# A change to a kernel

A Trainium2 kernel in raw Bass. Each change is traced through the code before it is run; then its result is given, and at the end why.

## The inputs

The reference program's inputs, by name, type and shape:

~~~text
x: float32 [6250, 256]
src: int32 [100000]
dst: int32 [100000]
L0_gnn_W_self: float32 [256, 256]
L0_gnn_W_neigh: float32 [256, 256]
L0_gnn_b: float32 [256]
L0_ffn_gamma: float32 [256]
L0_ffn_beta: float32 [256]
L0_ffn_Wr: float32 [256, 8]
L0_ffn_br: float32 [8]
L0_ffn_W1: float32 [8, 256, 512]
L0_ffn_b1: float32 [8, 512]
L0_ffn_W2: float32 [8, 512, 256]
L0_ffn_b2: float32 [8, 256]
~~~

## The kernel

This version passes the check below. Parts that the changes do not touch are left out, as marked.

~~~python
from contextlib import ExitStack
import concourse.bass as bass
from concourse import mybir
P = 128
F32 = mybir.dt.float32
I32 = mybir.dt.int32
ALU = mybir.AluOpType
ACT = mybir.ActivationFunctionType
AX = mybir.AxisListType
EPS = 1e-5
GT = 4
# ... lines 12 to 17 stand in the diff
    NB = NP // P
    NT = src.shape[1]
    NG = NT // GT
    NI = NG // GS
    DK = D // P
    NE, _, H = w1.shape
    HK = H // P
    R = D + 2
    NJ = (2 * NP + NE * (P - 1)) // P
# ... lines 27 to 33 stand in the diff
        def sem(name):
            return ctx.enter_context(nc.semaphore(name))
        bank = [ctx.enter_context(nc.psum_tensor(f"bank{i}", [P, 512], F32)) for i in range(8)]
        res = sb("res", [P, NB, D])
        w2_sb = res[:, :, :].rearrange("p b d -> p (b d)")[:, 0:HK * NE * D].rearrange("p (k e d) -> p k e d", k=HK, e=NE)
# ... lines 39 to 43 left out
        agg = sb("agg", [P, NB + 1, R])
        ring = sb("ring", [P, GS * GT, R])
        pool_a = ring[:, :, :].rearrange("p a r -> p (a r)")
        onehot = sb("onehot", [P, GS, GT, P])
        onehot_flat = onehot[:, :, :, :].rearrange("p a b c -> p (a b c)")
# ... lines 49 to 53 left out
        gb_sb = sb("gb_sb", [P, 2, DK])
        ident = sb("ident", [P, P])
        upper = sb("upper", [P, P])
        ones = sb("ones", [P, P])
        zrow = sb("zrow", [P, 1, R])
# ... lines 59 to 69 stand in the diff
        in_first = sb("in_first", [P, NG])
        base_f = in_first[0:1, :]
        in_second = sb("in_second", [P, NG])
        n_missed = sb("n_missed", [P, 2])
        missed_i = sb("missed_i", [1, 1], I32)
        stats = sb("stats", [P, NB, 6])
        mv = sb("mv", [P, NB, 2])
        rstd = sb("rstd", [P, NB])
        nmr = sb("nmr", [P, NB])
        stage = [sb("stage", [P, D]), onehot_flat[:, 2 * D:3 * D]]
        stage_t = [onehot_flat[:, s * D:(s + 1) * D].rearrange("p (k t) -> p k t", k=DK) for s in range(2)]
        stage_f = sb("stage_f", [P, DK, P])
# ... lines 82 to 91 left out
        stats_flat = stats[:, :, :].rearrange("p b s -> p (b s)")
        v1 = stats_flat[:, 2 * NB:3 * NB]
        v2 = sb("v2", [P, NB])
        i1 = stats_flat[:, 3 * NB:4 * NB]
        p1 = sb("p1", [P, NB])
# ... lines 97 to 118 stand in the diff
        x_in = [sem(f"x_in{c}") for c in range(LC_N)]
        w2_in = sem("w2_in")
        w1_in = sem("w1_in")
        b2_in = sem("b2_in")
        consts = sem("consts")
        zeroed = sem("zeroed")
        agg_zero = sem("agg_zero")
        ring_ones = sem("ring_ones")
        var_ready = sem("var_ready")
        root_ready = sem("root_ready")
# ... lines 129 to 135 stand in the diff
        miss_bc = sem("miss_bc")
        miss_ready = sem("miss_ready")
        idx_ready = sem("idx_ready")
        gathered = [sem(f"gathered{q}") for q in range(GS)]
        hot_ready = sem("hot_ready")
        summed = [sem(f"summed{q}") for q in range(GS)]
        added = [sem(f"added{q}") for q in range(GS)]
        f_staged = sem("f_staged")
        f_turned = sem("f_turned")
        f_copied = sem("f_copied")
        f_product = sem("f_product")
# ... lines 147 to 150 left out
        m_sum = sem("m_sum")
# ... lines 152 to 154 left out
        n_turned = [sem(f"n_turned{s}") for s in range(2)]
        n_copied = [sem(f"n_copied{s}") for s in range(2)]
        n_product = [sem(f"n_product{s}") for s in range(2)]
        x1_ready = [sem(f"x1_ready{s}") for s in range(2)]
        st1_ready = sem("st1_ready")
        z_ready = sem("z_ready")
        st2_ready = sem("st2_ready")
        xn_ready = sem("xn_ready")
# ... lines 163 to 176 stand in the diff
        xt_ready = sem("xt_ready")
        h_done = sem("h_done")
        h_biased = sem("h_biased")
# ... lines 180 to 183 left out
        y_ready = sem("y_ready")
        y_free = sem("y_free")
        y_biased = sem("y_biased")
        y_added = sem("y_added")
        chain = sem("chain")
        gate = sem("gate")
        gate_pe = sem("gate_pe")
        gate_act = sem("gate_act")
        block = ctx.enter_context(nc.Block())
# ... lines 193 to 199 stand in the diff
            for c in range(LC_N):
                s = slice(c * LC, (c + 1) * LC)
                sp.dma_start(res[:, s, :], x_v[:, s, :]).then_inc(x_in[c], 16)
            sp.dma_start(src_sb[:, :], src).then_inc(src_in, 16)
            sp.dma_start(ws_sb[:, :, :], w_self.rearrange("(k p) n -> p k n", p=P)).then_inc(small_in, 16)
            sp.dma_start(wn_sb[:, :, :], w_neigh.rearrange("(k p) n -> p k n", p=P)).then_inc(small_in, 16)
            sp.dma_start(bg_sb[:, :], b_gnn).then_inc(small_in, 16)
            sp.dma_start(wr_sb[:, :, :], w_r.rearrange("(k p) n -> p k n", p=P)).then_inc(small_in, 16)
            sp.dma_start(br_sb[:, :], b_r.broadcast_to([P, NE])).then_inc(small_in, 16)
            sp.dma_start(gb_sb[:, 0, :], gamma).then_inc(small_in, 16)
            sp.dma_start(gb_sb[:, 1, :], beta).then_inc(small_in, 16)
            for c in range(LC_N):
# ... lines 212 to 222 stand in the diff
                sp.dma_start(w1_sb[:, k, :, :], w1[:, k * P:(k + 1) * P, :].rearrange("e p h -> p e h")).then_inc(w1_in, 16)
            sp.dma_start(b1_sb, b1.broadcast_to([P, NE * H]).rearrange("p (e h) -> p e h", e=NE)).then_inc(w1_in, 16)
            sp.wait_ge(deg_ready, 1)
            sp.dma_start(b2_sb, b2.broadcast_to([P, NE * D]).rearrange("p (e d) -> p e d", e=NE)).then_inc(b2_in, 16)
            sp.dma_start(out[NP:NP + P, :], zrow[:, 0, 0:D]).then_inc(x1_out, 16)
            sp.wait_ge(st1_ready, NB + 1)
            for c in range(LC_N):
                s = slice(c * LC, (c + 1) * LC)
                sp.dma_start(out_v[:, s, :], res[:, s, :]).then_inc(x1_out, 16)
            sp.wait_ge(z_ready, NB)
# ... lines 233 to 268 stand in the diff
                    pool.wait_ge(idx_ready, GS * i + q + 1)
                    pool.wait_ge(summed[q], i + 1)
                    pool.sem_inc(gate, 1)
                    for t in range(GT):
                        pool.indirect_dma_start(ring[:, q * GT + t, 0:D], None, table,
                                                bass.IndirectOffsetOnAxis(idx[:, q, t:t + 1], 0)).then_inc(gathered[q], 16)
            pool.wait_ge(miss_ready, 1)
            n_miss = pool.value_load(missed_i[0:1, 0:1], min_val=0, max_val=NT * P)
            for q in range(GS):
                pool.wait_ge(summed[q], NI + 1)
            with pool.If(n_miss > 0):
                with pool.Fori(0, NT) as t:
                    pool.wait_ge(m_sum, NB * t + 1)
                    pool.tensor_copy(idx[:, 0, 0:1], src_sb[:, bass.ds(t, 1)]).then_inc(m_idx, 1)
                    pool.wait_ge(m_idx, t + 1)
# ... lines 284 to 329 stand in the diff
                act.wait_ge(stats_ready, c + 1)
                for b in range(c * LC, (c + 1) * LC):
                    act.activation(feat[:, b, :], res[:, b, :], ACT.Identity, bias=nmr[:, b:b + 1],
                                   scale=rstd[:, b:b + 1]).then_inc(feat_ready, 1)
            act.wait_ge(feat_ready, NB)
            act.wait_ge(src_in, 16)
            with act.Fori(0, NI) as i:
                for q in range(GS):
                    act.wait_ge(summed[q], i + 1)
                    act.copy(idx[:, q, :], src_sb[:, bass.ds(i * GS * GT + q * GT, GT)]).then_inc(idx_ready, 1)
# ... lines 340 to 349 stand in the diff
                act.wait_ge(n_turned[s], n + 1)
                act.activation(stage[s][:, :], agg[:, bass.ds(b, 1), 0:D], ACT.Copy, scale=rstd[:, bass.ds(b, 1)]).then_inc(n_staged[s], 1)
            def mean_turned(n, s):
                act.wait_ge(n_turned[s], n + 2)
                act.wait_ge(n_product[s], n + 1)
                act.copy(stage_t[s], bank[s][:, 0:D].rearrange("p (k t) -> p k t", k=DK)).then_inc(n_copied[s], 1)
# ... lines 356 to 362 left out
            root(0, NB, LC_N + 1)
            act.wait_ge(st1_ready, NB + 1)
            with act.Fori(0, NB) as b:
                act.activation(agg[:, bass.ds(b, 1), 0:D], res[:, bass.ds(b, 1), :], ACT.Identity,
# ... lines 367 to 378 stand in the diff
            def hidden_turned(j):
                act.wait_ge(gt_done, j + 1)
                if not isinstance(j, int) or j > 0:
                    act.wait_ge(y_done, j)
                act.copy(ht, bank[2][:, :].rearrange("p (k t) -> p k t", k=HK)).then_inc(ht_ready, 1)
            gelu(0)
            hidden_turned(0)
            with act.Fori(1, NJ) as j:
                gelu(j)
# ... lines 388 to 394 stand in the diff
            pe.matmul(bank[6][:, 0:NG], ones[0:1, :], base_f, start=True, stop=True).then_inc(base_bc, 1)
            pe.wait_ge(miss_sum, 1)
            pe.matmul(bank[7][0:1, 0:1], n_missed[:, 0:1], ones[:, 0:1], start=True, stop=True).then_inc(miss_bc, 1)
            pe.wait_ge(small_in, 16 * 7)
            pe.wait_ge(ring_ones, 1)
            def turn(to, block):
                for k in range(DK):
                    last = pe.transpose(to[:, k * P:(k + 1) * P], block[:, k * P:(k + 1) * P], ident[:, :])
                return last
            with pe.Fori(0, NI) as i:
                for q in range(GS):
                    pe.wait_ge(hot_ready, GS * i + q + 1)
                    pe.wait_ge(gathered[q], 16 * GT * (i + 1))
                    pe.wait_ge(added[q], i + 1)
                    for t in range(GT):
                        last = pe.matmul(bank[q][:, 0:D + 1], onehot[:, q, t, :], ring[:, q * GT + t, 0:D + 1],
# ... lines 411 to 424 left out
            with pe.If(n_miss > 0):
                with pe.Fori(0, NT) as t:
                    pe.wait_ge(m_gathered, 16 * (t + 1))
                    pe.sem_inc(gate_pe, 1)
                    with pe.Fori(0, NB) as w:
                        pe.wait_ge(m_hot, NB * t + w + 1)
                        pe.wait_ge(m_add, NB * t + w + 1)
                        pe.matmul(bank[0][:, 0:D + 1], onehot[:, 0, 0, :], ring[:, 0, 0:D + 1],
                                  start=True, stop=True).then_inc(m_sum, 1)
# ... lines 434 to 442 stand in the diff
                                     start=(k == 0), stop=(k == DK - 1))
                last.then_inc(done[s], 1)
            for turns, products in (((n_staged, n_copied, n_turned), (n_copied, x1_ready, wn_sb, D, n_product)),
                                    ((r_staged, r_copied, r_turned), (r_copied, logit_ready, wr_sb, NE, r_product))):
# ... lines 447 to 450 left out
                    turn_block(i + 1, 0, *turns)
                    product(i, 1, *products)
                product(NB // 2, 0, *products)
# ... lines 454 to 460 stand in the diff
            def expert_of(j):
                return pe.value_load(expert_i[0:1, bass.ds(j, 1)], min_val=0, max_val=NE - 1)
            def turn_rows(j, n, s):
                pe.wait_ge(row_in[s], 16 * (n + 1))
# ... lines 465 to 472 stand in the diff
                for k in range(DK):
                    last = pe.matmul(bank[1][:, :], xt[s][:, k, :], w1_sb[:, k, bass.ds(e, 1), :], start=(k == 0), stop=(k == DK - 1))
                last.then_inc(h_done, 1)
            def turn_hidden(j):
                pe.wait_ge(gelu_done, j + 1)
                if not isinstance(j, int) or j > 0:
                    pe.wait_ge(ht_ready, j)
# ... lines 480 to 502 stand in the diff
                for s in range(XS):
# ... lines 504 to 514 stand in the diff
                dve.sem_inc(s, 1)
            links = [0]
            def link(ins):
                links[0] += 1
                ins.then_inc(chain, 1)
                dve.wait_ge(chain, links[0])
# ... lines 521 to 528 left out
            for c in range(LC_N):
                dve.wait_ge(x_in[c], 16)
                for b in range(c * LC, (c + 1) * LC):
                    last = dve.bn_stats(stats[:, b, :], res[:, b, :])
                link(last)
                for b in range(c * LC, (c + 1) * LC):
                    last = dve.bn_aggr(mv[:, b, :], stats[:, b, :])
                link(last)
                scale_and_shift(c * LC, (c + 1) * LC, c + 1).then_inc(stats_ready, 1)
            dve.wait_ge(base_bc, 1)
            dve.wait_ge(consts, 7)
            link(dve.tensor_copy(base_i[:, :], bank[6][:, 0:NG]))
            by_group = inside[:, :].rearrange("p (g t) -> p g t", t=GT)
# ... lines 542 to 559 stand in the diff
            link(dve.tensor_scalar(in_first[:, :], in_second[:, :], -1.0, 1.0, ALU.mult, ALU.add))
            dve.wait_ge(miss_bc, 1)
            dve.tensor_copy(missed_i[:, :], bank[7][0:1, 0:1]).then_inc(miss_ready, 1)
            dve.wait_ge(agg_zero, 1)
# ... lines 564 to 570 stand in the diff
                blk = dve.value_load(block_i[0:1, bass.ds(g, 1)], min_val=0, max_val=NB - 1)
                dve.wait_ge(summed[q], i + 2)
                if q:
                    dve.wait_ge(added[q - 1], i + 2)
                else:
                    dve.wait_ge(added[GS - 1], i + 1)
                for n, mask in ((0, in_first), (1, in_second)):
                    a = agg[:, bass.ds(blk + n, 1), 0:D + 1].rearrange("p o d -> p (o d)")
# ... lines 579 to 589 stand in the diff
                dve.tensor_tensor(r, r, bank[5][:, 0:D], ALU.add).then_inc(res_added, 1)
            n_miss = dve.value_load(missed_i[0:1, 0:1], min_val=0, max_val=NT * P)
            dve.wait_ge(added[GS - 1], NI + 1)
            with dve.If(n_miss > 0):
                with dve.Fori(0, NT) as t:
                    with dve.Fori(0, NB) as w:
                        dve.wait_ge(m_sum, NB * t + w + 1)
# ... lines 597 to 619 left out
            for b in range(NB):
                last = dve.bn_aggr(mv[:, b, :], stats[:, b, :])
            link(last)
            scale_and_shift(0, NB, LC_N + 1).then_inc(st1_ready, 1)
            with dve.Fori(0, NB) as b:
                dve.wait_ge(z_ready, b + 1)
                dve.bn_stats(stats[:, bass.ds(b, 1), :].rearrange("p o d -> p (o d)"),
                             agg[:, bass.ds(b, 1), 0:D].rearrange("p o d -> p (o d)")).then_inc(st2_ready, 1)
            dve.wait_ge(st2_ready, NB)
            for b in range(NB):
# ... lines 630 to 652 stand in the diff
            def over_e(t):
                return t.unsqueeze(2).broadcast_to([P, NB, NE])
            iota_e = iota[:, 0:NE].unsqueeze(1).broadcast_to([P, NB, NE])
# ... lines 656 to 666 left out
            link(dve.tensor_tensor(both, choice1, choice2, ALU.add))
            dve.tensor_tensor(v2[:, :], v2[:, :], v1, ALU.subtract).then_inc(chosen, 1)
            dve.wait_ge(chosen, 2)
            dve.tensor_scalar(v1, p2[:, :], 1.0, None, ALU.add).then_inc(chosen, 1)
# ... lines 671 to 676 stand in the diff
            for e in range(NE):
                last = dve.tensor_tensor_scan(incl[:, :, e], ones_b, total[:, :, e], 0.0, ALU.mult, ALU.add)
            link(last)
            link(dve.tensor_scalar(tiles_i[:, :], incl[:, NB - 1, :], float(P - 1), None, ALU.add))
# ... lines 681 to 685 left out
            link(dve.tensor_tensor(work, work, bank[6][:, 0:BE].rearrange("p (b e) -> p b e", e=NE), ALU.add))
            link(dve.scalar_tensor_tensor(out=work, in0=offset[:, :].unsqueeze(1).broadcast_to([P, NB, NE]), scalar=float(P),
                                          in1=work, op0=ALU.mult, op1=ALU.add))
            for k, choice in ((0, choice1), (1, choice2)):
# ... lines 690 to 704 stand in the diff
                return dve.value_load(expert_i[0:1, bass.ds(j, 1)], min_val=0, max_val=NE - 1)
            def rows_turned(j, s):
                dve.wait_ge(t_done, j + 1)
                for k in range(DK):
                    last = dve.tensor_scalar(xt[s][:, k, :], bank[0][:, k * P:(k + 1) * P], gb_sb[:, 0, k:k + 1],
                                             gb_sb[:, 1, k:k + 1], ALU.mult, ALU.add)
# ... lines 711 to 741 stand in the diff
                dve_step(j, j % XS)
            with dve.Fori(2, NJ // XS - 1) as i:
                for s in range(XS):
# ... lines 745 to 753 stand in the diff
    import concourse.bacc as bacc
    from concourse.bass_utils import run_bass_kernel_spmd
    n, d = x.shape
    lc = LC * P
# ... lines 758 to 782 left out
~~~

## The check

Each version is built for the chip and then run in the instruction-level simulator with its race detector on. The run must end, and the outputs must be finite and agree with the reference within bounds. A version can fail by a data race, a semaphore race, a deadlock, NaN or inf, wrong values, a read of memory that it has not written, or a refusal by the build. The simulator fills memory that was never written with NaN and refuses most reads of bytes that still belong to an earlier tile. The race detector takes semaphore waits and drains, with what follows from them, as order. Queue order serves between TensorE's matmuls and transposes, except in the row-tile case below; on another engine it does not order a compute instruction's write after an earlier compute instruction's read, whatever the distance. It also counts as data races, when nothing orders them, two engines on one PSUM bank and 32-partition quadrant, reads included; two matmuls from different row tiles of one tiling mode into one bank and quadrant; and two Pool instructions in which different Q7 cores both read or both write the same 16 partitions, the cores being counted from each operand's start partition. A wait on an engine's compute instruction covers its earlier compute instructions. Most reads of SBUF or PSUM bytes last written under another tensor's name are refused, padding included.

## Change 1, to the kernel above

~~~diff
--- before.py
+++ after.py
@@ -12,6 +12,7 @@
 GS = 4
 LC = 7
 XS = 3
+LM = 7
 LOWEST = -3.0e38
 def build(nc, x, src, dst, w_self, w_neigh, b_gnn, gamma, beta, w_r, b_r, w1, b1, w2, b2, out):
     NP, D = x.shape
@@ -27,7 +28,7 @@
     LC_N = NB // LC
     assert NB % LC == 0 and NG % GS == 0 and NI == NB and NJ % XS == 0 and NB * NE <= 512
     table = nc.dram_tensor("feature_table", [NP, D], F32, kind="Internal").ap()
-    slots = nc.dram_tensor("slot_rows", [NJ * P, R], F32, kind="Internal").ap()
+    rows_tab = nc.dram_tensor("expert_rows", [NP + P, R], F32, kind="Internal").ap()
     with ExitStack() as ctx:
         def sb(name, shape, dt=F32):
             return ctx.enter_context(nc.sbuf_tensor(name, shape, dt))
@@ -59,11 +60,13 @@
         iota = sb("iota", [P, P])
         iota_p = sb("iota_p", [P, 1])
         node_no = sb("node_no", [P, NB])
+        empty_no = sb("empty_no", [P, 1])
         src_sb = sb("src_sb", [P, NT], I32)
         idx = sb("idx", [P, GS, GT], I32)
         dst_i = sb("dst_i", [P, NT], I32)
         inside = sb("inside", [P, NT])
-        target = sb("target", [P, NT])
+        target_all = sb("target", [P, NT + GT])
+        target = target_all[:, 0:NT]
         missed = sb("missed", [P, NT])
         base_i = sb("base_i", [P, NG], I32)
         block_i = sb("block_i", [1, NG], I32)
@@ -97,22 +100,34 @@
         p2 = sb("p2", [P, NB])
         slot_f = stats_flat[:, 0:2 * NB].rearrange("p (k b) -> p k b", k=2)
         slot_i = sb("slot_i", [P, 2, NB], I32)
+        part_i = sb("part_i", [P, 2, NB], I32)
+        slot_row = stats_flat[:, 4 * NB:6 * NB]
+        slot_tile = in_second[:, 0:2 * NB]
+        signed_no = in_second[:, 2 * NB:4 * NB]
         tiles_i = sb("tiles_i", [P, NE], I32)
         tiles_f = sb("tiles_f", [P, NE])
         tiles_c = sb("tiles_c", [P, NE])
         offset = sb("offset", [P, NE])
         reach = onehot_flat[0:1, 0:NJ * NE].rearrange("p (j e) -> p j e", e=NE)
-        iota_j = sb("iota_j", [1, NJ])
         expert_f = in_first[0:1, 0:NJ]
+        hots = onehot_flat[:, 0:2 * LM * P].rearrange("p (s m c) -> p s m c", s=2, m=LM)
+        picks = pool_a[:, NE * D:NE * D + 2 * LM * NJ].rearrange("p (s m j) -> p s m j", s=2, m=LM)
+        of_slot = target[:, 0:NJ]
+        is_empty = target[:, NJ:2 * NJ]
+        of_choice = inside[:, 0:2 * NJ].rearrange("p (j k) -> p j k", k=2)
+        node_i = base_i[:, 0:NJ]
         b2_sb = pool_a[:, 0:NE * D].rearrange("p (e d) -> p e d", e=NE)
-        row = [agg[:, s, :] for s in range(XS)]
-        y_out = [agg[:, XS + s, 0:D] for s in range(XS)]
-        xt = [agg[:, 2 * XS + s, 0:D].rearrange("p (k t) -> p k t", k=DK) for s in range(XS)]
-        row_tail = [sb(f"row_tail{s}", [P, R - D]) for s in range(XS)]
+        behind = res[:, :, :].rearrange("p b d -> p (b d)")[:, HK * NE * D:]
+        row = [behind[:, s * R:(s + 1) * R] for s in range(XS)]
+        y_out = [behind[:, XS * R + s * D:XS * R + (s + 1) * D] for s in range(XS)]
+        xt = [behind[:, XS * (R + D) + s * D:XS * (R + D) + (s + 1) * D].rearrange("p (k t) -> p k t", k=DK) for s in range(XS)]
+        weight = [sb(f"weight{s}", [P, 2]) for s in range(XS)]
         row_id = [sb(f"row_id{s}", [P, 1], I32) for s in range(XS)]
+        add_id = [sb(f"add_id{s}", [P, 1], I32) for s in range(XS)]
         hid = pool_a[:, NE * D:NE * D + H]
         ht = pool_a[:, NE * D + H:NE * D + 2 * H].rearrange("p (k t) -> p k t", k=HK)
-        assert NE * D + 2 * H <= GS * GT * R and 3 * XS <= NB
+        assert NE * D + max(2 * H, 2 * LM * NJ) <= GS * GT * R and HK * NE * D + XS * (R + 2 * D) <= NB * D
+        assert 2 * NJ <= NT and (2 * NB) % (2 * LM) == 0 and NJ <= P
         small_in = sem("small_in")
         dst_in = sem("dst_in")
         src_in = sem("src_in")
@@ -129,7 +144,6 @@
         stats_ready = sem("stats_ready")
         feat_ready = sem("feat_ready")
         table_out = sem("table_out")
-        slots_zero = sem("slots_zero")
         base_ready = sem("base_ready")
         base_bc = sem("base_bc")
         miss_sum = sem("miss_sum")
@@ -163,14 +177,20 @@
         r_staged = [sem(f"r_staged{s}") for s in range(2)]
         r_turned = [sem(f"r_turned{s}") for s in range(2)]
         r_copied = [sem(f"r_copied{s}") for s in range(2)]
+        r_copied_act = [sem(f"r_copied_act{s}") for s in range(2)]
         r_product = [sem(f"r_product{s}") for s in range(2)]
         logit_ready = [sem(f"logit_ready{s}") for s in range(2)]
         x1_out = sem("x1_out")
         chosen = sem("chosen")
         counted = sem("counted")
-        plan_ready = sem("plan_ready")
-        scattered = sem("scattered")
-        p2_set = sem("p2_set")
+        rows_done = sem("rows_done")
+        rows_out = sem("rows_out")
+        picks_ready = [sem(f"picks_ready{s}") for s in range(2)]
+        picked = [sem(f"picked{s}") for s in range(2)]
+        lists_summed = sem("lists_summed")
+        lists_ready = sem("lists_ready")
+        id_set = sem("id_set")
+        weight_set = sem("weight_set")
         row_in = [sem(f"row_in{s}") for s in range(XS)]
         row_free = sem("row_free")
         t_done = sem("t_done")
@@ -193,7 +213,7 @@
         def rows(t):
             return t.rearrange("(b p) d -> p b d", p=P)
         x_v, table_v, out_v = rows(x), rows(table), rows(out[0:NP, :])
-        slots_v = slots.rearrange("(j p) r -> j p r", p=P)
+        rows_v = rows(rows_tab[0:NP, :])
         @block.sync
         def _(sp):
             sp.dma_start(dst_i[:, :], dst).then_inc(dst_in, 16)
@@ -212,11 +232,8 @@
                 s = slice(c * LC, (c + 1) * LC)
                 sp.wait_ge(feat_ready, (c + 1) * LC)
                 sp.dma_start(table_v[:, s, :], feat[:, s, :]).then_inc(table_out, 16)
-            sp.wait_ge(zeroed, 3)
-            NZ = NJ // 7
-            for c in range(7):
-                sp.dma_start(slots.rearrange("(c j p) r -> c p j r", p=P, c=7)[c],
-                             zrow[:, :, :].broadcast_to([P, NZ, R])).then_inc(slots_zero, 16)
+            sp.wait_ge(zeroed, 1)
+            sp.dma_start(rows_tab[NP:NP + P, :], zrow[:, 0, :]).then_inc(rows_out, 16)
             sp.wait_ge(f_staged, NB)
             sp.wait_ge(table_out, 16 * LC_N)
             for k in range(DK):
@@ -233,36 +250,26 @@
             sp.wait_ge(x1_out, 16 * (LC_N + 1))
             for k in range(HK):
                 sp.dma_start(w2_sb[:, k, :, :], w2[:, k * P:(k + 1) * P, :].rearrange("e p d -> p e d")).then_inc(w2_in, 16)
-            sp.wait_ge(scattered, 2 * 16 * NB)
-            def load_row(j, s):
-                sp.dma_start(row[s], slots_v[bass.ds(j, 1), :, :].rearrange("o p r -> (o p) r")).then_inc(row_in[s], 16)
-            for s in range(XS):
-                load_row(s, s)
-            with sp.Fori(1, NJ // XS) as i:
-                for s in range(XS):
-                    sp.wait_ge(row_free, XS * i + s - XS + 1)
-                    load_row(XS * i + s, s)
-            for s in range(XS):
-                sp.wait_ge(row_in[s], 16 * (NJ // XS))
-            sp.wait_ge(y_added, 16 * NJ)
+            sp.wait_ge(rows_done, 1)
+            for c in range(LC_N):
+                s = slice(c * LC, (c + 1) * LC)
+                sp.dma_start(rows_v[:, s, :], agg[:, s, :]).then_inc(rows_out, 16)
+            sp.wait_ge(rows_out, 16 * (LC_N + 1))
         @block.gpsimd
         def _(pool):
             pool.memset(ones[:, :], 1.0).then_inc(consts, 1)
             pool.iota(iota[:, :], [[1, P]], base=0, channel_multiplier=0, allow_small_or_imprecise_dtypes=True).then_inc(consts, 1)
             pool.iota(iota_p[:, :], [[0, 1]], base=0, channel_multiplier=1, allow_small_or_imprecise_dtypes=True).then_inc(consts, 1)
-            pool.iota(node_no[:, :], [[P, NB]], base=0, channel_multiplier=1, allow_small_or_imprecise_dtypes=True).then_inc(consts, 1)
-            pool.iota(iota_j[:, :], [[1, NJ]], base=0, channel_multiplier=0, allow_small_or_imprecise_dtypes=True).then_inc(consts, 1)
+            pool.iota(node_no[:, :], [[P, NB]], base=1, channel_multiplier=1, allow_small_or_imprecise_dtypes=True).then_inc(consts, 1)
+            pool.iota(empty_no[:, :], [[0, 1]], base=NP + 1, channel_multiplier=1, allow_small_or_imprecise_dtypes=True).then_inc(consts, 1)
             pool.wait_ge(consts, 1)
             pool.affine_select(out=ident[:, :], in_=ones[:, :], compare_op=ALU.is_equal, fill=0.0,
                                base=0, pattern=[[-1, P]], channel_multiplier=1).then_inc(consts, 1)
             pool.affine_select(out=upper[:, :], in_=ones[:, :], compare_op=ALU.is_gt, fill=0.0,
                                base=0, pattern=[[1, P]], channel_multiplier=-1).then_inc(consts, 1)
-            pool.memset(zrow[:, :, 0:D + 1], 0.0).then_inc(zeroed, 1)
-            pool.iota(zrow[:, 0, D + 1:R], [[0, 1]], base=NP, channel_multiplier=1, allow_small_or_imprecise_dtypes=True).then_inc(zeroed, 1)
+            pool.memset(zrow[:, :, :], 0.0).then_inc(zeroed, 1)
             pool.memset(ring[:, :, D:D + 1], 1.0).then_inc(ring_ones, 1)
             pool.memset(agg[:, :, :], 0.0).then_inc(agg_zero, 1)
-            pool.wait_ge(agg_zero, 1)
-            pool.sem_inc(zeroed, 1)
             pool.wait_ge(table_out, 16 * LC_N)
             with pool.Fori(0, NI) as i:
                 for q in range(GS):
@@ -284,46 +291,52 @@
                     pool.sem_inc(gate, 1)
                     pool.indirect_dma_start(ring[:, 0, 0:D], None, table,
                                             bass.IndirectOffsetOnAxis(idx[:, 0, 0:1], 0)).then_inc(m_gathered, 16)
-            def staged(b, n, s):
-                pool.wait_ge(xn_ready, b + 1)
-                pool.wait_ge(r_turned[s], n + 1)
+            def copy_id(to, j, n):
+                pool.tensor_copy(to[:, :], node_i[:, bass.ds(j, 1)]).then_inc(id_set, 1)
+                pool.wait_ge(id_set, n)
                 pool.sem_inc(gate, 1)
-                pool.tensor_copy(stage[s][:, :], agg[:, bass.ds(b, 1), 0:D].rearrange("p o d -> p (o d)")).then_inc(r_staged[s], 1)
-            staged(0, 0, 0)
-            with pool.Fori(0, NB // 2) as i:
-                staged(2 * i + 1, i, 1)
-                staged(2 * i + 2, i + 1, 0)
-            pool.wait_ge(plan_ready, 1)
-            pool.wait_ge(slots_zero, 16 * 7)
-            for k in range(2):
-                if k == 1:
-                    pool.wait_ge(p2_set, 1)
-                for b in range(NB):
-                    pool.indirect_dma_start(slots, bass.IndirectOffsetOnAxis(slot_i[:, k, b:b + 1], 0),
-                                            agg[:, b, :], None).then_inc(scattered, 16)
-            pool.wait_ge(x1_out, 16 * (LC_N + 1))
-            def add_rows(j, s):
+            def gather_rows(j, s, n):
+                copy_id(row_id[s], j, n)
+                pool.indirect_dma_start(row[s], None, rows_tab, bass.IndirectOffsetOnAxis(row_id[s][:, :], 0)).then_inc(row_in[s], 16)
+            def add_rows(j, s, n):
+                copy_id(add_id[s], j, n)
                 pool.wait_ge(y_ready, j + 1)
                 pool.sem_inc(gate, 1)
-                pool.indirect_dma_start(out, bass.IndirectOffsetOnAxis(row_id[s][:, :], 0),
+                pool.indirect_dma_start(out, bass.IndirectOffsetOnAxis(add_id[s][:, :], 0),
                                         y_out[s], None, compute_op=ALU.add).then_inc(y_added, 16)
             def added_before(j):
                 pool.wait_ge(y_added, 16 * j)
                 pool.sem_inc(y_free, 1)
-            add_rows(0, 0)
-            for j in range(1, XS):
+            def pool_step(j, s, first=False):
+                if not first:
+                    added_before(j)
+                add_rows(j, s, 2 * j + XS + 2)
+                pool.wait_ge(row_free, j + 2)
+                gather_rows(j + XS + 1, (s + 1) % XS, 2 * j + XS + 3)
+            pool.wait_ge(lists_ready, 1)
+            pool.wait_ge(rows_out, 16 * (LC_N + 1))
+            pool.wait_ge(x1_out, 16 * (LC_N + 1))
+            for j in range(XS):
+                gather_rows(j, j, j + 1)
+            pool.wait_ge(row_free, 1)
+            gather_rows(XS, 0, XS + 1)
+            for j in range(XS):
+                pool_step(j, j, first=(j == 0))
+            with pool.Fori(1, NJ // XS - 2) as i:
+                for s in range(XS):
+                    pool_step(XS * i + s, s)
+            for j in range(NJ - 2 * XS, NJ - XS - 1):
+                pool_step(j, j % XS)
+            for j in range(NJ - XS - 1, NJ):
                 added_before(j)
-                add_rows(j, j)
-            with pool.Fori(1, NJ // XS) as i:
-                for s in range(XS):
-                    added_before(XS * i + s)
-                    add_rows(XS * i + s, s)
+                add_rows(j, j % XS, NJ + 1 + j)
+            pool.wait_ge(y_added, 16 * NJ)
         @block.scalar
         def _(act):
             def root(lo, hi, n):
                 act.wait_ge(var_ready, n)
                 act.activation(rstd[:, lo:hi], rstd[:, lo:hi], ACT.Sqrt).then_inc(root_ready, 1)
-            for s in (f_copied, *n_copied):
+            for s in (f_copied, *n_copied, *r_copied_act):
                 act.sem_inc(s, 1)
             for c in range(LC_N):
                 root(c * LC, (c + 1) * LC, c + 1)
@@ -340,10 +353,9 @@
                     if q == 0:
                         act.wait_ge(f_turned, i + 1)
                         act.copy(stage[0][:, :], feat[:, bass.ds(i, 1), :]).then_inc(f_staged, 1)
-                    if q == 1:
-                        act.wait_ge(f_turned, i + 2)
-                        act.wait_ge(f_product, i + 1)
-                        act.copy(stage_f[:, :, :], bank[4][:, 0:D].rearrange("p (k t) -> p k t", k=DK)).then_inc(f_copied, 1)
+                act.wait_ge(f_turned, i + 2)
+                act.wait_ge(f_product, i + 1)
+                act.copy(stage_f[:, :, :], bank[4][:, 0:D].rearrange("p (k t) -> p k t", k=DK)).then_inc(f_copied, 1)
             act.wait_ge(deg_ready, 1)
             act.wait_ge(f_product, NB + 1)
             def mean(b, n, s):
@@ -367,12 +379,25 @@
                                bias=nmr[:, bass.ds(b, 1)], scale=rstd[:, bass.ds(b, 1)]).then_inc(z_ready, 1)
             root(0, NB, LC_N + 2)
             act.wait_ge(st2_ready, NB + 1)
-            with act.Fori(0, NB) as b:
+            def normal_row(b, n, s):
                 z = agg[:, bass.ds(b, 1), 0:D]
+                act.wait_ge(r_staged[s], n + 1)
+                act.sem_inc(gate_act, 1)
                 act.activation(z, z, ACT.Identity, bias=nmr[:, bass.ds(b, 1)], scale=rstd[:, bass.ds(b, 1)]).then_inc(xn_ready, 1)
+            def turned_half(n, s):
+                act.wait_ge(r_turned[s], n + 2)
+                act.wait_ge(r_product[s], n + 1)
+                act.activation(stage_t[s][:, 0, :], bank[s][:, 0:P], ACT.Identity,
+                               bias=gb_sb[:, 1, 0:1], scale=gb_sb[:, 0, 0:1]).then_inc(r_copied_act[s], 1)
+            normal_row(0, 0, 0)
+            with act.Fori(0, NB // 2) as i:
+                normal_row(2 * i + 1, i, 1)
+                turned_half(i, 0)
+                normal_row(2 * i + 2, i + 1, 0)
+                turned_half(i, 1)
+            turned_half(NB // 2, 0)
             act.wait_ge(chosen, 1)
             act.activation(p2[:, :], v2[:, :], ACT.Exp).then_inc(chosen, 1)
-            act.wait_ge(plan_ready, 1)
             def gelu(j):
                 act.wait_ge(h_biased, j + 1)
                 act.activation(hid, hid, ACT.Gelu).then_inc(gelu_done, 1)
@@ -388,7 +413,7 @@
                 hidden_turned(j)
         @block.tensor
         def _(pe):
-            for s in (*summed, f_turned, f_product, m_sum, *n_turned, *n_product, *r_turned, *r_product):
+            for s in (*picked, *summed, f_turned, f_product, m_sum, *n_turned, *n_product, *r_turned, *r_product):
                 pe.sem_inc(s, 1)
             pe.wait_ge(consts, 7)
             pe.wait_ge(base_ready, 1)
@@ -434,9 +459,13 @@
             def turn_block(n, s, staged, copied, turned):
                 pe.wait_ge(staged[s], n + 1)
                 pe.wait_ge(copied[s], n + 1)
+                if copied is r_copied:
+                    pe.wait_ge(r_copied_act[s], n + 1)
                 turn(bank[s], stage[s]).then_inc(turned[s], 1)
             def product(n, s, copied, used, weights, width, done):
                 pe.wait_ge(copied[s], n + 2)
+                if copied is r_copied:
+                    pe.wait_ge(r_copied_act[s], n + 2)
                 pe.wait_ge(used[s], n + 1)
                 for k in range(DK):
                     last = pe.matmul(bank[2 + s][:, 0:width], stage_t[s][:, k, :], weights[:, k, :],
@@ -454,7 +483,17 @@
             pe.wait_ge(chosen, 3)
             pe.matmul(bank[6][:, 0:BE], upper[:, :], missed[:, 0:BE], start=True, stop=True).then_inc(counted, 1)
             pe.matmul(bank[7][:, 0:BE], ones[:, :], missed[:, 0:BE], start=True, stop=True).then_inc(counted, 1)
-            pe.wait_ge(plan_ready, 1)
+            def zeros_product(**flags):
+                return pe.matmul(bank[4][:, 0:NJ], zrow[:, 0, 0:P], iota[:, 0:NJ], **flags)
+            pe.wait_ge(zeroed, 1)
+            zeros_product(start=True, stop=False)
+            with pe.Fori(0, NB // LM) as i:
+                for s in range(2):
+                    pe.wait_ge(picks_ready[s], i + 1)
+                    for m in range(LM):
+                        last = pe.matmul(bank[4][:, 0:NJ], hots[:, s, m, :], picks[:, s, m, :], start=False, stop=False)
+                    last.then_inc(picked[s], 1)
+            zeros_product(start=False, stop=True).then_inc(lists_summed, 1)
             pe.wait_ge(w1_in, 16 * (DK + 1))
             pe.wait_ge(w2_in, 16 * HK)
             pe.wait_ge(b2_in, 16)
@@ -465,8 +504,7 @@
                 if not isinstance(j, int) or j > 0:
                     pe.wait_ge(xt_ready, j)
                 turn(bank[0], row[s]).then_inc(t_done, 1)
-            def hidden(j, s):
-                e = expert_of(j)
+            def hidden(j, s, e):
                 pe.wait_ge(xt_ready, j + 1)
                 if not isinstance(j, int) or j > 0:
                     pe.wait_ge(h_biased, j)
@@ -480,23 +518,22 @@
                 for k in range(HK):
                     last = pe.transpose(bank[2][:, k * P:(k + 1) * P], hid[:, k * P:(k + 1) * P], ident[:, :])
                 last.then_inc(gt_done, 1)
-            def results(j):
-                e = expert_of(j)
+            def results(j, e):
                 pe.wait_ge(ht_ready, j + 1)
                 if not isinstance(j, int) or j > 0:
                     pe.wait_ge(y_biased, j)
                 for k in range(HK):
                     last = pe.matmul(bank[3][:, 0:D], ht[:, k, :], w2_sb[:, k, bass.ds(e, 1), :], start=(k == 0), stop=(k == HK - 1))
                 last.then_inc(y_done, 1)
-            def pe_step(j, n, s, peeled=False):
+            def pe_step(j, n, s):
+                e, e_before = expert_of(j), expert_of(j - 1)
                 turn_hidden(j - 1)
-                s1 = (s + 1) % XS
-                turn_rows(j + 1, n + (s + 1) // XS, s1)
-                hidden(j, s)
-                results(j - 1)
+                turn_rows(j + 1, n + (s + 1) // XS, (s + 1) % XS)
+                hidden(j, s, e)
+                results(j - 1, e_before)
             turn_rows(0, 0, 0)
             turn_rows(1, 0, 1)
-            hidden(0, 0)
+            hidden(0, 0, expert_of(0))
             for j in (1, 2):
                 pe_step(j, 0, j)
             with pe.Fori(1, NJ // XS - 1) as i:
@@ -504,11 +541,12 @@
                     pe_step(XS * i + s, i, s)
             for j in range(NJ - XS, NJ - 1):
                 pe_step(j, j // XS, j % XS)
+            e, e_before = expert_of(NJ - 1), expert_of(NJ - 2)
             turn_hidden(NJ - 2)
-            hidden(NJ - 1, (NJ - 1) % XS)
-            results(NJ - 2)
+            hidden(NJ - 1, (NJ - 1) % XS, e)
+            results(NJ - 2, e_before)
             turn_hidden(NJ - 1)
-            results(NJ - 1)
+            results(NJ - 1, e)
         @block.vector
         def _(dve):
             for s in (*added, res_added, m_add, *x1_ready, *logit_ready, *r_copied):
@@ -542,18 +580,18 @@
             link(dve.tensor_tensor(by_group, dst_i[:, :].rearrange("p (g t) -> p g t", t=GT),
                                    base_i[:, :].unsqueeze(2).broadcast_to([P, NG, GT]), ALU.subtract))
             link(dve.tensor_scalar(missed[:, :], inside[:, :], 0.0, None, ALU.is_ge))
-            link(dve.tensor_scalar(target[:, :], inside[:, :], float(P), None, ALU.is_lt))
-            link(dve.tensor_tensor(inside[:, :], missed[:, :], target[:, :], ALU.mult))
-            link(dve.tensor_scalar(target[:, :], inside[:, :], -1.0, 1.0, ALU.mult, ALU.add))
-            link(dve.tensor_reduce(n_missed[:, 0:1], target[:, :], AX.X, ALU.add))
+            link(dve.tensor_scalar(target, inside[:, :], float(P), None, ALU.is_lt))
+            link(dve.tensor_tensor(inside[:, :], missed[:, :], target, ALU.mult))
+            link(dve.tensor_scalar(target, inside[:, :], -1.0, 1.0, ALU.mult, ALU.add))
+            link(dve.tensor_reduce(n_missed[:, 0:1], target, AX.X, ALU.add))
             dve.sem_inc(miss_sum, 1)
-            link(dve.scalar_tensor_tensor(out=missed[:, :], in0=dst_i[:, :], scalar=1.0, in1=target[:, :],
+            link(dve.scalar_tensor_tensor(out=missed[:, :], in0=dst_i[:, :], scalar=1.0, in1=target,
                                           op0=ALU.add, op1=ALU.mult))
             link(dve.tensor_scalar(missed[:, :], missed[:, :], -1.0, None, ALU.add))
             link(dve.tensor_scalar(dst_i[:, :], dst_i[:, :], P - 1, None, ALU.bitwise_and))
-            link(dve.scalar_tensor_tensor(out=target[:, :], in0=dst_i[:, :], scalar=1.0, in1=inside[:, :],
+            link(dve.scalar_tensor_tensor(out=target, in0=dst_i[:, :], scalar=1.0, in1=inside[:, :],
                                           op0=ALU.add, op1=ALU.mult))
-            link(dve.tensor_scalar(target[:, :], target[:, :], -1.0, None, ALU.add))
+            link(dve.tensor_scalar(target, target, -1.0, None, ALU.add))
             link(dve.tensor_scalar(block_i[:, :], base_i[0:1, :], 7, None, ALU.arith_shift_right))
             link(dve.tensor_scalar(base_i[:, :], base_i[:, :], P - 1, None, ALU.bitwise_and))
             link(dve.tensor_scalar(in_second[:, :], base_i[:, :], iota_p[:, 0:1], None, ALU.is_gt))
@@ -564,7 +602,7 @@
             def one_hots(i, q):
                 dve.wait_ge(summed[q], i + 1)
                 dve.tensor_tensor(onehot[:, q, :, :], iota[:, :].unsqueeze(1).broadcast_to([P, GT, P]),
-                                  target[:, bass.ds(i * GS * GT + q * GT, GT)].unsqueeze(2).broadcast_to([P, GT, P]),
+                                  target_all[:, bass.ds(i * GS * GT + q * GT, GT)].unsqueeze(2).broadcast_to([P, GT, P]),
                                   ALU.is_equal).then_inc(hot_ready, 1)
             def add_sums(i, q):
                 g = i * GS + q
@@ -579,11 +617,13 @@
                     last = dve.scalar_tensor_tensor(out=a, in0=bank[q][:, 0:D + 1], scalar=mask[:, bass.ds(g, 1)],
                                                     in1=a, op0=ALU.mult, op1=ALU.add)
                 last.then_inc(added[q], 1)
+            dve.memset(target_all[:, NT:NT + GT], -1.0).then_inc(chain, 1)
+            links[0] += 1
+            dve.wait_ge(chain, links[0])
+            one_hots(0, 0)
             with dve.Fori(0, NI) as i:
-                one_hots(i, 0)
                 for q in range(GS):
-                    if q + 1 < GS:
-                        one_hots(i, q + 1)
+                    one_hots(i + (q + 1) // GS, (q + 1) % GS)
                     add_sums(i, q)
                 dve.wait_ge(f_product, i + 2)
                 r = res[:, bass.ds(i, 1), :].rearrange("p o d -> p (o d)")
@@ -630,23 +670,28 @@
                 last = dve.bn_aggr(mv[:, b, :], stats[:, b, :])
             link(last)
             scale_and_shift(0, NB, LC_N + 2).then_inc(st2_ready, 1)
+            def normal_block(b, n, s):
+                dve.wait_ge(r_turned[s], n + 1)
+                dve.tensor_scalar(stage[s][:, :], agg[:, bass.ds(b, 1), 0:D], rstd[:, bass.ds(b, 1)], nmr[:, bass.ds(b, 1)],
+                                  ALU.mult, ALU.add).then_inc(r_staged[s], 1)
             def turned(n, s):
                 dve.wait_ge(r_turned[s], n + 2)
                 dve.wait_ge(r_product[s], n + 1)
-                for k in range(DK):
-                    last = dve.tensor_scalar(stage_t[s][:, k, :], bank[s][:, k * P:(k + 1) * P], gb_sb[:, 0, k:k + 1],
-                                             gb_sb[:, 1, k:k + 1], ALU.mult, ALU.add)
-                last.then_inc(r_copied[s], 1)
+                dve.tensor_scalar(stage_t[s][:, 1, :], bank[s][:, P:2 * P], gb_sb[:, 0, 1:2],
+                                  gb_sb[:, 1, 1:2], ALU.mult, ALU.add).then_inc(r_copied[s], 1)
             def logit_block(b, n, s):
                 dve.wait_ge(r_product[s], n + 2)
                 dve.tensor_tensor(inside[:, bass.ds(b * NE, NE)], bank[2 + s][:, 0:NE], br_sb[:, :],
                                   ALU.add).then_inc(logit_ready[s], 1)
-            turned(0, 0)
+            normal_block(0, 0, 0)
             with dve.Fori(0, NB // 2) as i:
+                normal_block(2 * i + 1, i, 1)
+                turned(i, 0)
+                logit_block(2 * i, i, 0)
+                normal_block(2 * i + 2, i + 1, 0)
                 turned(i, 1)
-                logit_block(2 * i, i, 0)
-                turned(i + 1, 0)
                 logit_block(2 * i + 1, i, 1)
+            turned(NB // 2, 0)
             logit_block(NB - 1, NB // 2, 0)
             dve.wait_ge(logit_ready[0], NB // 2 + 2)
             dve.wait_ge(logit_ready[1], NB // 2 + 1)
@@ -671,6 +716,9 @@
             dve.wait_ge(chosen, 3)
             link(dve.reciprocal(p1[:, :], v1))
             link(dve.tensor_tensor(p2[:, :], p2[:, :], p1[:, :], ALU.mult))
+            dve.wait_ge(xn_ready, NB)
+            dve.tensor_copy(agg[:, 0:NB, D], p1[:, :])
+            dve.tensor_copy(agg[:, 0:NB, D + 1], p2[:, :]).then_inc(rows_done, 1)
             dve.wait_ge(counted, 2)
             link(dve.tensor_copy(total, bank[7][:, 0:BE].rearrange("p (b e) -> p b e", e=NE)))
             ones_b = ones[:, 0:NB]
@@ -690,15 +738,36 @@
                 link(dve.tensor_tensor(total, choice, work, ALU.mult))
                 link(dve.tensor_reduce(slot_f[:, k, :], total, AX.X, ALU.add))
             link(dve.tensor_copy(slot_i[:, :, :], slot_f))
-            link(dve.tensor_tensor(reach, iota_j[:, :].unsqueeze(2).broadcast_to([1, NJ, NE]),
+            link(dve.tensor_tensor(reach, iota[0:1, 0:NJ].unsqueeze(2).broadcast_to([1, NJ, NE]),
                                    tiles_c[0:1, :].unsqueeze(1).broadcast_to([1, NJ, NE]), ALU.is_ge))
             link(dve.tensor_reduce(expert_f, reach, AX.X, ALU.add))
             link(dve.tensor_scalar(expert_i[:, :], expert_f, float(NE - 1), None, ALU.min))
-            dve.wait_ge(xn_ready, NB)
-            link(dve.tensor_copy(agg[:, 0:NB, D + 1], node_no[:, :]))
-            dve.tensor_copy(agg[:, 0:NB, D], p1[:, :]).then_inc(plan_ready, 1)
-            dve.wait_ge(scattered, 16 * NB)
-            dve.tensor_copy(agg[:, 0:NB, D], p2[:, :]).then_inc(p2_set, 1)
+            link(dve.tensor_scalar(part_i[:, :, :], slot_i[:, :, :], P - 1, None, ALU.bitwise_and))
+            link(dve.tensor_copy(slot_row, part_i[:, :, :].rearrange("p k b -> p (k b)")))
+            link(dve.tensor_scalar(slot_i[:, :, :], slot_i[:, :, :], 7, None, ALU.arith_shift_right))
+            link(dve.tensor_copy(slot_tile, slot_i[:, :, :].rearrange("p k b -> p (k b)")))
+            dve.tensor_copy(signed_no[:, 0:NB], node_no[:, :])
+            link(dve.tensor_scalar(signed_no[:, NB:2 * NB], node_no[:, :], -1.0, None, ALU.mult))
+            def pick(i, s):
+                m0 = 2 * LM * i + LM * s
+                dve.wait_ge(picked[s], i + 1)
+                dve.tensor_tensor(hots[:, s, :, :], iota[:, :].unsqueeze(1).broadcast_to([P, LM, P]),
+                                  slot_row[:, bass.ds(m0, LM)].unsqueeze(2).broadcast_to([P, LM, P]), ALU.is_equal)
+                for m in range(LM):
+                    last = dve.tensor_scalar(picks[:, s, m, :], iota[:, 0:NJ], slot_tile[:, bass.ds(m0 + m, 1)],
+                                             signed_no[:, bass.ds(m0 + m, 1)], ALU.is_equal, ALU.mult)
+                last.then_inc(picks_ready[s], 1)
+            with dve.Fori(0, NB // LM) as i:
+                for s in range(2):
+                    pick(i, s)
+            dve.wait_ge(lists_summed, 1)
+            link(dve.tensor_scalar(of_choice[:, :, 1], bank[4][:, 0:NJ], 0.0, None, ALU.is_lt))
+            link(dve.tensor_scalar(of_choice[:, :, 0], of_choice[:, :, 1], -1.0, 1.0, ALU.mult, ALU.add))
+            link(dve.tensor_copy(is_empty, bank[4][:, 0:NJ]))
+            link(dve.scalar_tensor_tensor(out=of_slot, in0=is_empty, scalar=-1.0, in1=is_empty, op0=ALU.mult, op1=ALU.max))
+            link(dve.tensor_scalar(is_empty, of_slot, 0.0, None, ALU.is_equal))
+            link(dve.scalar_tensor_tensor(out=of_slot, in0=is_empty, scalar=empty_no[:, 0:1], in1=of_slot, op0=ALU.mult, op1=ALU.add))
+            dve.tensor_scalar(node_i, of_slot, -1.0, None, ALU.add).then_inc(lists_ready, 1)
             dve.wait_ge(w1_in, 16 * (DK + 1))
             dve.wait_ge(b2_in, 16)
             def expert_of(j):
@@ -711,31 +780,33 @@
                 last.then_inc(xt_ready, 1)
                 if not isinstance(j, int) or j >= XS:
                     dve.wait_ge(y_ready, j - XS + 1)
-                dve.tensor_copy(row_tail[s][:, :], row[s][:, D:R]).then_inc(row_free, 1)
-            def hidden_bias(j):
-                e = expert_of(j)
+                dve.tensor_tensor(weight[s][:, :], row[s][:, D:R],
+                                  of_choice[:, bass.ds(j, 1), :].rearrange("p o k -> p (o k)"), ALU.mult).then_inc(row_free, 1)
+            def hidden_bias(j, e):
                 dve.wait_ge(h_done, j + 1)
                 if not isinstance(j, int) or j > 0:
                     dve.wait_ge(gt_done, j)
                 dve.tensor_tensor(hid, bank[1][:, :], b1_sb[:, bass.ds(e, 1), :].rearrange("p o h -> p (o h)"),
                                   ALU.add).then_inc(h_biased, 1)
-            def weighted(j, s):
-                e = expert_of(j)
+            def weighted(j, s, e):
+                dve.wait_ge(row_free, j + 1)
+                dve.tensor_tensor(weight[s][:, 0:1], weight[s][:, 0:1], weight[s][:, 1:2], ALU.add).then_inc(weight_set, 1)
                 dve.wait_ge(y_done, j + 1)
                 if not isinstance(j, int) or j >= XS:
                     dve.wait_ge(y_free, j - XS + 1)
-                dve.tensor_copy(row_id[s][:, :], row_tail[s][:, 1:2])
                 dve.tensor_tensor(y_out[s], bank[3][:, 0:D], b2_sb[:, bass.ds(e, 1), :].rearrange("p o d -> p (o d)"),
                                   ALU.add).then_inc(y_biased, 1)
                 dve.wait_ge(y_biased, j + 1)
-                dve.tensor_scalar(y_out[s], y_out[s], row_tail[s][:, 0:1], None, ALU.mult).then_inc(y_ready, 1)
+                dve.wait_ge(weight_set, j + 1)
+                dve.tensor_scalar(y_out[s], y_out[s], weight[s][:, 0:1], None, ALU.mult).then_inc(y_ready, 1)
             def dve_step(j, s):
+                e, e_before = expert_of(j), expert_of(j - 1)
                 rows_turned(j + 1, (s + 1) % XS)
-                hidden_bias(j)
-                weighted(j - 1, (s - 1) % XS)
+                hidden_bias(j, e)
+                weighted(j - 1, (s - 1) % XS, e_before)
             rows_turned(0, 0)
             rows_turned(1, 1)
-            hidden_bias(0)
+            hidden_bias(0, expert_of(0))
             for j in range(1, XS + 1):
                 dve_step(j, j % XS)
             for j in range(XS + 1, 2 * XS):
@@ -745,9 +816,10 @@
                     dve_step(XS * i + s, s)
             for j in range(NJ - XS, NJ - 1):
                 dve_step(j, j % XS)
-            hidden_bias(NJ - 1)
-            weighted(NJ - 2, (NJ - 2) % XS)
-            weighted(NJ - 1, (NJ - 1) % XS)
+            e, e_before = expert_of(NJ - 1), expert_of(NJ - 2)
+            hidden_bias(NJ - 1, e)
+            weighted(NJ - 2, (NJ - 2) % XS, e_before)
+            weighted(NJ - 1, (NJ - 1) % XS, e)
 def kernel(x, src, dst, L0_gnn_W_self, L0_gnn_W_neigh, L0_gnn_b, L0_ffn_gamma, L0_ffn_beta, L0_ffn_Wr, L0_ffn_br,
            L0_ffn_W1, L0_ffn_b1, L0_ffn_W2, L0_ffn_b2):
     import numpy as np
~~~

### Trace

1. The hunks in diff order.
- Constants and DRAM: `LM = 7`; `rows_tab` [NP+P, R] replaces the slot table.
- Buffers: adds `empty_no`, `part_i`, `weight`, `add_id`, and a `target_all` GT columns wider. `hots`, `picks`, `slot_row`, `slot_tile`, `signed_no`, `of_slot`, `is_empty`, `of_choice`, `node_i` alias old storage. `row`, `y_out`, `xt` move from `agg` to `res` behind `w2_sb`.
- Semaphores: the scatter ones go. `r_copied_act`, `rows_done`, `rows_out`, `picks_ready`, `picked`, the list semaphores, `id_set` and `weight_set` come.
- Sync: stores zero rows and `agg` into `rows_tab`; its row loads go.
- Pool: router staging and scatters go; gathers by `node_i` interleave with the adds.
- Scalar: the `f_copied` copy moves after the q loop; `normal_row` waits on `r_staged`; `turned_half` is new.
- Tensor: extra `r_copied_act` waits; list products in bank 4; expert values passed as arguments.
- Vector: one-hots run one group ahead; `normal_block` stages the router input; half copies; `pick`; list decode; two-column weight.

2. Sizes. NT = 16·NB. Take NB = 49, NE = 8, D = 256, H = 512 as a set consistent with the asserts. NJ = 105, divisible by 3. `hots` ends at 1792 of 2048 columns. `behind` has 12544 − 8192 = 4352 columns and needs 3·770 = 2310. `slot_row` is columns 4NB:6NB of `stats_flat`, apart from `slot_f`, `v1` and `i1`. New private storage is small.

3. One-hots one ahead. Does the last trip read past `target`? At i = NI−1, q = 3 the call is `one_hots(NI, 0)`, reading columns NT..NT+3. `dve.memset(target_all[:, NT:NT + GT], -1.0)` wrote these under the same tensor, and a wait on `chain` follows. It waits `summed[0]` ≥ NI+1, which is one preset plus NI sums, so it is met. `hot_ready` still counts 4i+q+1 at trip (i, q). Its write covers `stage_t`, which ACT later fills only after `deg_ready`.

4. The `f_copied` move. Could ACT block PE? ACT first issues the idx copies for q = 0..3, waiting `summed[q]` ≥ i+1, sums of trip i−1. Those are done before PE enters trip i, so the copy is delayed but not in a cycle. PE's turn and product there are left out.

5. Router staging. DVE now runs `normal_block(0, 0, 0)`: `dve.wait_ge(r_turned[s], n + 1)`, then `dve.tensor_scalar(stage[s][:, :], agg[...], rstd[:, bass.ds(b, 1)], nmr[:, bass.ds(b, 1)], ...)`. Who wrote `rstd` and `nmr`? The instruction just before on the same engine is the last one of `scale_and_shift(0, NB, LC_N + 2).then_inc(st2_ready, 1)`. Only definitions stand between.

6. Which wait orders the two? `r_turned[0]` ≥ 1 is met by `pe.sem_inc` at PE's start, `for s in (..., *r_turned, ...)`, so it carries nothing about DVE's tail. DVE has no wait on `st2_ready` ≥ NB+1; its only one, `dve.wait_ge(st2_ready, NB)`, is earlier and covers the bn_stats. ACT has the wait, `act.wait_ge(st2_ready, NB + 1)`, but DVE does not wait on ACT here.

7. Does `scale_and_shift` wait inside for its own result? Its body is left out, yet it returns an unfinished instruction on which the caller hangs `then_inc(st2_ready, 1)`. Nothing inside can have waited on that increment. ACT uses `st2_ready` as the signal that its `bias=nmr[...]` and `scale=rstd[...]` are complete, so that returned instruction is naturally the final write of the pair.

8. Does DVE's queue order serve? The Trainium skill's VectorE page says the drain between DVE operations does not make a same-engine read after write safe. It measures a [P,1] statistic used as the next operation's scalar operand being read stale. This is that form. The kernel wraps such pairs in `link` elsewhere, and the new code adds `dve.wait_ge(weight_set, j + 1)` for a similar pair.

9. Was the earlier version exposed? Its first DVE step was `turned(0, 0)`, waiting `r_turned[0]` ≥ 2. That came after PE's transpose, after Pool's staging, after `xn_ready`, after ACT's wait on `st2_ready`, and it did not read `nmr`. Removing that staging removed the chain. For b = 1, `normal_block(1, 0, 1)` waits `r_turned[1]` ≥ 1, also preset, and reads `nmr` column 1 just as unordered. At b = 2, `turned(0, 0)` has waited `r_turned[0]` ≥ 2, but that follows PE's turn of `stage[0]` after `r_staged[0]`, a later DVE instruction, so from there the write is covered.

10. The rest of the router. ACT's in-place `normal_row` waits `r_staged[s]` ≥ n+1, so DVE's read of that block is complete. `turned_half` and `turned` both read `bank[s]`. Are two engines on one bank and quadrant? ACT reads columns 0:128 after `r_turned[s]` ≥ n+2, and DVE reads 128:256 of the same bank after the same wait. No line orders them, so ACT and DVE reads of bank s can coincide. The Trainium skill's PSUM page counts this pair, reads included, as a collision even on disjoint columns. This is a second fault of the same class.

11. Lists. The `zeros_product` start opens bank 4, and 7 trips of 2·7 products cover 98 = 2·NB columns of `slot_row`. `picked[s]` ≥ i+1 guards reuse. Empty slots get NP+1+p, minus 1 giving NP+p, within the NP+P rows.

12. Pool counts. Four gathers give `id_set` 4; add 0 expects 5, gather 4 expects 6, and in general 2j+5 and 2j+6. After j = 100 it is 206; add 101 expects NJ+1+101 = 207. The last gather is 104. `row_free` ≥ j+2 needs `rows_turned(j+1)`, which DVE reaches before `weighted(j)`, so no cycle.

13. Weighing. Counts, aliases and bounds close. Two unordered pairs remain: DVE's `nmr` write against its own next read, certain on every schedule and met first, then ACT and DVE reading bank s. Both are data races, so the forecast is that the detector reports one at the start of the router stage.

Verdict before the run: it fails with a data race (chance of passing: 4 in 100).

### Result

The version failed with a data race.

~~~text
RaceCondition: Single-core race (core 0)
READ(nmr) without proper synchronization with prior op WRITE(nmr) which is DVE instruction #1029, but this READ is only synchronized with DVE instructions through #1028.
Prior Instruction I-2408 : DVE TensorScalarPtr wait:S[chain]>=43 out=[dt.float32@nmr_set:[[49, 128], [1, 49]]] in=[dt.float32@mv_set:[[98, 128], [2, 49]], -1, dt.float32@rstd_set:[[49, 128], [1, 49]]] op0=AluOpType.mult reverse0=False op1=AluOpType.mult reverse1=False apply_transpose=False is_tensor_scalar_addr=False is_scalar_tensor_tensor=True is_tensor_tensor_scan=False negate_second_output=False  update:S[st2_ready]++1
Current Instruction I-2410 : DVE TensorScalarPtr wait:S[r_turned0]>=1 out=[dt.float32@stage_set:[[256, 128], [1, 256]]] in=[dt.float32@agg_set:[[12900, 128], [1, 256]], dt.float32@rstd_set:[[49, 128], [1, 1]], dt.float32@nmr_set:[[49, 128], [1, 1]]] op0=AluOpType.mult reverse0=False op1=AluOpType.add reverse1=False apply_transpose=False is_tensor_scalar_addr=False is_scalar_tensor_tensor=False is_tensor_tensor_scan=False negate_second_output=False  update:S[r_staged0]++1
~~~

## Trying a fix

Steps 5 to 8 found it: I-2408 writes `nmr` as DVE instruction #1029, while I-2410 waits only `r_turned0` >= 1, the preset, so its knowledge stops at #1028. Step 10's pair, `turned_half` against `turned` on `bank[s]`, needs an order too.

~~~diff
--- before.py
+++ after.py
@@ -388,4 +388,5 @@
                 act.wait_ge(r_turned[s], n + 2)
                 act.wait_ge(r_product[s], n + 1)
+                act.wait_ge(r_copied[s], n + 2)
                 act.activation(stage_t[s][:, 0, :], bank[s][:, 0:P], ACT.Identity,
                                bias=gb_sb[:, 1, 0:1], scale=gb_sb[:, 0, 0:1]).then_inc(r_copied_act[s], 1)
@@ -684,4 +685,5 @@
                 dve.tensor_tensor(inside[:, bass.ds(b * NE, NE)], bank[2 + s][:, 0:NE], br_sb[:, :],
                                   ALU.add).then_inc(logit_ready[s], 1)
+            dve.wait_ge(st2_ready, NB + 1)
             normal_block(0, 0, 0)
             with dve.Fori(0, NB // 2) as i:
~~~

`st2_ready` reaches NB+1 only with the `nmr` write, so every later `normal_block` is covered. `r_copied[s]` holds one preset plus n+1 copies, so ACT reads `bank[s]` after DVE's copy n. No cycle: DVE reaches `turned(n, s)` before the `logit_block` that needs ACT's half, and PE's next turn waits for both halves. The remaining risk is a fault in the list or expert stages, which the run never reached. Chance of passing: 80 in 100.

The patched version passed the check.

The run confirms that the version with both waits passes; it was not run on a chip. The patch cures the reported race and orders the two reads of `bank[s]`. It gives up an overlap: ACT's half of a block now waits for DVE's half, though the work stays shared. ACT's older waits on `r_turned[s]` and `r_product[s]` become redundant there. The `r_copied` hunk was not tested alone, so its need is not proven by a run.

## Why change 1 failed

The deciding rule is the check's: queue order does not serve on DVE, so a read of `nmr` there needs a drain or a wait, directly or through another engine, that covers the write. A wait that counts the increment of the write or of a later DVE compute instruction does so. The Trainium skill's VectorE page agrees. Before the change Pool staged the blocks after `xn_ready`, behind ACT's wait for NB + 1.

For `bank[s]` the check's rule counts two engines on one bank and quadrant, reads included. Earlier, DVE alone copied both halves.

A chip might be harmed at block 0 (not run): the page's statistic was one column, while I-2408 writes 49 and block 0 reads the first.

The trace in hindsight. The forecast of a data race was right. Steps 5 and 6 decided it: the write of `nmr` just before, and an `r_turned[0]` ≥ 1 met by the preset. The body of `scale_and_shift` is left out; step 7 inferred that its last instruction is still pending, and I-2408 confirms this. The 49 and 256 of step 2 agree with the printed operands.

Step 10's unordered reads of `bank[s]` were never reported, since the failing run stopped earlier and the patched version orders them; they follow from the code and the check's rule. The patched version ran to the end and passed, which agrees with the counts of steps 11 and 12 without testing each number.

To carry over. When a change moves a read onto the engine that wrote the bytes, check that a drain or a wait, directly or through other engines, orders the read after the write. A wait that a preset alone meets does not. When a change splits a PSUM read between two engines, check that the halves are ordered or lie in different banks or different 32-partition quadrants.
